# A change to a kernel

A Trainium2 kernel in raw Bass for eight cores. Each change is traced through the code before it is run; then its result is given, and at the end why.

## The inputs

The reference program's inputs, by name, type and shape, before any split over the cores:

~~~text
L0_attn_x: float32 [8, 1024, 256]
L0_attn_Wq_down: float32 [256, 1024]
L0_attn_Wk_down: float32 [256, 1024]
L0_attn_Wv_down: float32 [256, 1024]
L0_attn_Wq_up_c: float32 [64, 8]
L0_attn_Wq_up_e: float32 [64, 8]
L0_attn_Wk_up_c: float32 [64, 8]
L0_attn_Wk_up_e: float32 [64, 8]
L0_attn_Wv_up: float32 [64, 16]
L0_attn_Wc: float32 [256, 256]
L0_ffn_Win: float32 [256, 64]
L0_ffn_bin_: float32 [64]
L0_ffn_W1: float32 [64, 16]
L0_ffn_b1: float32 [64, 16]
L0_ffn_W2: float32 [64, 16]
L0_ffn_b2: float32 [64]
L0_ffn_Wout: float32 [64, 256]
L0_ffn_bout: float32 [256]
L0_c: float32 [8, 256]
L0_wmod: float32 [256, 1536]
L1_attn_W_in: float32 [1024, 256]
L1_attn_conv_w: float32 [512, 4]
L1_attn_conv_b: float32 [512]
L1_attn_A_log: float32 [16]
L1_attn_D: float32 [512]
L1_attn_W_x: float32 [96, 512]
L1_attn_W_dt: float32 [512, 64]
L1_attn_b_dt: float32 [512]
L1_attn_W_out: float32 [256, 512]
L1_ffn_W_exp: float32 [256, 1024]
L1_ffn_b_exp: float32 [1024]
L1_ffn_up_weights: float32 [10, 512, 2, 2]
L1_ffn_up_bias: float32 [1024]
L1_ffn_down_weights: float32 [10, 512, 2, 2]
L1_ffn_W_con: float32 [1024, 256]
L1_ffn_b_con: float32 [256]
L1_ffn_down_bias: float32 [256]
L1_c: float32 [8, 256]
L1_wmod: float32 [256, 1536]
~~~

## The kernel

This version passes the check below. Parts that the changes do not touch are left out, as marked.

~~~python
from contextlib import ExitStack
import concourse.bass as bass
from concourse import mybir
P = 128
ALU = mybir.AluOpType
ACT = mybir.ActivationFunctionType
F32 = mybir.dt.float32
BF16 = mybir.dt.bfloat16
I32 = mybir.dt.int32
AX_X = mybir.AxisListType.X
MASKED = -1e30
LN_EPS = 1e-5
HALF = 512
DONE = 10 ** 6
class Count:
    def __init__(self, sem, per, unit=1):
        self.sem, self.per, self.unit, self.made = sem, per, unit, 0
    def step(self, ins):
        self.made += 1
        ins.then_inc(self.sem, self.unit)
    def at(self, n):
        return n * self.unit
class After:
    def __init__(self, count, before):
        self.sem, self.step, self.count, self.before = count.sem, count.step, count, before
    def at(self, n):
        return self.count.at(self.before + n)
def adaln_kernel(nc, t):
    T, C = t["out"].shape
    H, L, DH, DE = 16, 64, 16, 8
    NT, CT, NH = T // P, C // P, T // HALF
    SCALE = float(DH) ** -0.5
    M, J = 64, 16
    DI, TAPS = t["L1_attn_conv_w"].shape
    R = t["L1_attn_W_dtT"].shape[0]
    S = t["L1_attn_A_log"].shape[0]
    DTL = DI // P
    F = t["L1_ffn_W_expT"].shape[0]
    FT = F // P
    LOW, HIGH = P.bit_length() - 1, FT.bit_length() - 1
    LOW_W = sum(FT * 2 ** (lv + 1) for lv in range(LOW))
# ... lines 42 to 53 stand in the diff
              for h in range(g * HG, (g + 1) * HG) for q in range(half * NT // NH, (half + 1) * NT // NH)
              for a in range(0, (q + 1) * P, HALF)]
    first_part = [min(n for n, part in enumerate(SPARTS) if part[0] == u) for u in range(len(UNITS))]
    parts_to = first_part[1:] + [len(SPARTS)]
# ... lines 58 to 87 stand in the diff
        sems = {}
        def ev(name):
            if name not in sems:
                sems[name] = ctx.enter_context(nc.semaphore(name))
            return sems[name]
        counts = []
        def count(name, per, unit=1):
            counts.append((name, Count(ev(name), per, unit)))
            return counts[-1][1]
        PS = ctx.enter_context(nc.psum_tensor("PS", [P, 8, 512], F32))
        ident = sb("ident", [P, P])
# ... lines 99 to 101 left out
        cos = sb("cos", [P, T])
# ... lines 103 to 109 left out
        w1, b1, w2 = (ffn0_rows[:, 2 + n * J:2 + (n + 1) * J] for n in range(3))
        w_out0 = ffn0_rows[:, 2 + 3 * J:]
        diag_w2 = sb("diag_w2", [P, J, P])
# ... lines 113 to 116 left out
        a_neg = sb("a_neg", [P, S])
# ... lines 118 to 133 left out
        X = sb("X", [P, NT, C])
# ... lines 135 to 137 left out
        mod_tile = sb("mod_tile", [P, 3, 2 * CT])
# ... lines 139 to 146 stand in the diff
        path_half = sb("path_half", [P, T // 2])
        xr_last = sb("xr_last", [P, DTL, TAPS - 1])
        h_last = sb("h_last", [P, S, DTL])
# ... lines 150 to 152 left out
        z_tiles = z_places + [sin[:, n * DI:(n + 1) * DI] for n in range(2)]
        scaled_t = [path_half[:, :], w_v[:, :, :].rearrange("p k c -> p (k c)")]
# ... lines 155 to 162 left out
        def part(at, cols, dt=F32, rows=P):
            words = cols if dt == F32 else cols // 2
            assert at + words <= ARENA, (at, words)
            v = arena[0:rows, at:at + words]
            return v if dt == F32 else v.bitcast(dt)
        at = 0
# ... lines 169 to 176 stand in the diff
        c_bc = path_half[:, :].rearrange("p (l k c) -> p l k c", l=2, k=CT)
# ... lines 178 to 189 left out
        V_COLS = NT * H * (DH + 1)
        v_flat = part(16384, V_COLS + 16)
        v_aug = v_flat[:, 0:V_COLS].rearrange("p (i h d) -> p i h d", i=NT, h=H)
        P_AT = 16384 + V_COLS + 16
        rope_e, rope_r, qk_rest, pieces = [], [], [], []
        for at in (8192, P_AT):
# ... lines 196 to 201 left out
        oT = part(P_AT + P_RING * HALF + NT * C, HALF)
        o_rec = recip[:, :, :].rearrange("p a i -> p (a i)").rearrange("p (i h) -> p i h", h=HG)
        def tiles_at(at, n):
            return [part(at + HALF * i, HALF) for i in range(n)]
# ... lines 206 to 213 left out
        def k_half0(g):
            return tiles_at(8192 + 1024 * g, 2)
        def k_half1(g):
            return tiles_at(12288 + 1024 * g, 2)
        sp_c = [k_half0(0), tiles_at(21504, 2)]
# ... lines 219 to 226 stand in the diff
        gl = [dt_t[0] + dtx[0], [v[:, d, :] for v in h_all for d in range(DTL)]]
        def state(n):
            return h_all[n // DTL % 2][:, n % DTL, :]
# ... lines 230 to 234 left out
            return x.rearrange("(i p) c -> p i c", p=P)[:, half_tiles(h), :]
# ... lines 236 to 242 stand in the diff
        norm_ready = count("norm_ready", 1)
# ... lines 244 to 256 left out
        piece3 = count("piece3", 4)
# ... lines 258 to 274 stand in the diff
            c = count(name, NH * per)
            return [After(c, h * per) for h in range(NH)]
        yT_psum, yT_ready = in_a_row("yT_psum", CT), in_a_row("yT_ready", CT)
# ... lines 278 to 280 left out
        g0_ready = in_a_row("g0_ready", 1)
        ffn0_psum, ffn0_added = in_a_row("ffn0_psum", 2), in_a_row("ffn0_added", 2)
# ... lines 283 to 290 stand in the diff
        dtx_ready = in_a_row("dtx_ready", DTL)
# ... lines 292 to 299 left out
        a_ready = count("a_ready", NH * TILES)
        u_ready = count("u_ready", NH * TILES)
        h_ready = count("h_ready", NH * TILES)
# ... lines 303 to 310 stand in the diff
        yg_ready = count("yg_ready", NT)
# ... lines 312 to 324 left out
        def whole(bank):
            return PS[:, bank, :]
# ... lines 327 to 330 left out
        def due(parts):
            return [[next(steps), steps] for steps in parts]
        def advance(parts, until):
            while True:
                first = min(parts, key=lambda part: part[0])
                if first[0] > until:
                    return
                first[0] = next(first[1], DONE)
        def place(h, p):
            return LATE + p if h else FRONT_AT + F_PACE * p
        def at_scan(n):
            return SCAN_AT + SCAN_STEP * n
# ... lines 343 to 346 left out
        def own_step(engine, eng, ins):
            o = own[engine]
            o.step(ins)
# ... lines 350 to 356 stand in the diff
                if PIECE_OF[m][i] == n:
                    rows = slice(ROWS * e + i, KROWS, 2 * ROWS)
# ... lines 359 to 363 left out
        def _(sp):
# ... lines 365 to 373 left out
            sp.dma_start(cos[:, :], t["cos"]).then_inc(ev("rope_loads"), 16)
# ... lines 375 to 379 left out
            sp.dma_start(ones_d, ones_row).then_inc(ev("ones_out"), 16)
# ... lines 381 to 387 left out
            def wait(c, n):
                sp.wait_ge(c.sem, c.at(n))
# ... lines 390 to 394 left out
            for e in range(2):
                wait(piece3, 3 + e)
# ... lines 397 to 409 stand in the diff
                wait(b_out[h], 1)
                for s in range(S):
# ... lines 412 to 425 left out
        def _(pool):
            pool.memset(ones_row, 1.0).then_inc(ev("ones_row_set"), 1)
            pool.memset(ones_f[:, :], 1.0).then_inc(ev("ones_f_set"), 1)
            pool.memset(ident[:, :], 0.0).then_inc(ev("made"), 1)
            pool.memset(mask_qk[:, :], 0.0).then_inc(ev("made"), 1)
            pool.memset(mask_kq[:, :], 0.0).then_inc(ev("made"), 1)
            pool.memset(slots[:, :, :], MASKED).then_inc(ev("made"), 1)
            pool.wait_ge(ev("made"), 4)
            pool.affine_select(out=ident[:, :], in_=ident[:, :], compare_op=ALU.not_equal, fill=1.0, base=0,
                               pattern=[[-1, P]], channel_multiplier=1).then_inc(ev("made"), 1)
            pool.affine_select(out=mask_qk[:, :], in_=mask_qk[:, :], compare_op=ALU.is_ge, fill=MASKED, base=0,
                               pattern=[[-1, P]], channel_multiplier=1).then_inc(ev("made"), 1)
# ... lines 438 to 440 left out
            pool.tensor_copy(identb[:, :], ident[:, :]).then_inc(ev("made"), 1)
# ... lines 442 to 495 left out
            def wait(c, n):
                pool.wait_ge(c.sem, c.at(n))
# ... lines 498 to 564 left out
            def steps(h):
                for d in range(DTL):
                    yield place(h, 74 + 3 * d)
                    wait(dt_corr[h], d + 1)
                    wait(dt_max[h], d + 1)
                    dt_sum[h].step(pool.tensor_tensor(dt_t[h][d], dt_t[h][d], sp_c[h][d % 2], ALU.add))
                for d in range(DTL):
                    yield place(h, 85 + 0.5 * d)
                    wait(dt_ln[h], d + 1)
                    wait(dt_sum[h], d + 1)
                    dt_ready[h].step(pool.tensor_tensor(dt_t[h][d], dt_t[h][d], sp_e[h][d], ALU.add))
                    wait(dt_ready[h], d + 1)
                    dtx_ready[h].step(pool.tensor_tensor(dtx[h][d], dt_t[h][d], xs[h][:, d, :], ALU.mult))
            def inputs():
                for n in range(NH * TILES):
                    yield at_scan(n) - 3
                    h, s, d = n // TILES, n // DTL, n % DTL
                    if n == 0:
                        wait(s_psum, CHUNKS)
                    if n % TILES < DTL:
                        wait(dtx_ready[h], d + 1)
                    wait(bb_in[s % 2], s // 2 + 1)
                    if n >= URING:
                        wait(h_ready, n - URING + 1)
                    u_ready.step(pool.tensor_tensor(u_r[n % URING], dtx[h][d], bb[s % 2], ALU.mult))
            def last_states():
                for s in range(S):
# ... lines 592 to 598 stand in the diff
            act.dma_start(z_first[:, 4, C:C + 3 * 48], t["up_blocks"]).then_inc(ev("bd_loads"), 16)
            act.wait_ge(ev("c_loaded"), 16)
            A(cT[:, :, :], cT[:, :, :], ACT.Silu).then_inc(ev("c_silu"), 1)
# ... lines 602 to 655 left out
            def wait(c, n):
                act.wait_ge(c.sem, c.at(n))
            def norm_odd(n, h):
                act.wait_ge(ev("mod_b_ready"), 2)
                wait(ln_ready[n][h], 1)
                for i in range(h * TH + 1, (h + 1) * TH, 2):
                    ln_odd[n][h].step(A(normal[n][:, i], X[:, i], ACT.Identity, bias=norm[:, 5, i:i + 1],
                                        scale=norm[:, 4, i:i + 1]))
            def norm_turned(n, h):
                l, kind = n // 2, (n % 2) * 2
# ... lines 666 to 669 left out
            def steps(h):
# ... lines 671 to 691 left out
                for d in range(DTL):
                    yield place(h, 53 + 3 * d)
                    wait(xr_psum[h], d + 1)
                    conv0[h].step(A(xs[h][:, d, :], whole(FRONT[h][d % 2]), ACT.Identity, bias=conv_b[:, d:d + 1],
                                    scale=conv_w[:, d, TAPS - 1:TAPS]))
# ... lines 697 to 700 left out
                yield place(h, 69)
                wait(xd_psum[h], 1)
# ... lines 703 to 710 stand in the diff
                    wait(dt_psum[h], d + 1)
                    dt_abs[h].step(A(e, psum, ACT.Abs, bias=b_dt[:, d:d + 1]))
                    dt_max[h].step(A(dt_t[h][d], psum, ACT.Relu, bias=b_dt[:, d:d + 1]))
                    wait(dt_abs[h], d + 1)
                    dt_exp[h].step(A(e, e, ACT.Exp, scale=-1.0))
                yield place(h, 84)
# ... lines 717 to 728 stand in the diff
                    z_kept.step(A(z_tiles[h * TH + i], whole(FRONT[h][i % 2]), ACT.Copy))
            def probabilities():
                for n in range(CHUNKS):
                    yield chunk_time(n) + 0.6
                    wait(s_psum, n + 1)
                    if n >= P_RING:
                        wait(pv_done, n - P_RING + 1)
                    p_ready.step(A(pT[n % P_RING], whole(S_BANKS[n % 2]), ACT.Exp, scale=SCALE))
            def state_rates():
                yield UP_AT + 10
                act.wait_ge(ev("ssm_loads"), 16 * SSM_LOADS)
                A(a_neg[:, :], a_neg[:, :], ACT.Exp).then_inc(ev("a_exp"), 1)
                act.wait_ge(ev("a_exp"), 1)
# ... lines 742 to 765 stand in the diff
                for i in range(h * TH, (h + 1) * TH):
# ... lines 767 to 792 left out
        def _(dve):
            V = nc.vector
            def own_(ins):
                own_step("dve", dve, ins)
# ... lines 797 to 877 left out
            def wait(c, n):
                dve.wait_ge(c.sem, c.at(n))
# ... lines 880 to 930 left out
            third_piece(3)
# ... lines 932 to 988 stand in the diff
                    wait(psum, p + 1)
                    added.step(V.tensor_tensor(X[:, rows, :], source[:, rows, :], pair(FRONT[h][p]), ALU.add))
# ... lines 991 to 1002 left out
            def steps(h):
# ... lines 1004 to 1008 left out
                wait(r0_used[h], J)
# ... lines 1010 to 1014 left out
                for d in range(DTL):
# ... lines 1016 to 1020 left out
                    for j in range(1, TAPS):
                        tap = conv_w[:, d, TAPS - 1 - j:TAPS - j]
                        ins = V.scalar_tensor_tensor(out=x[:, j:], in0=xr[:, 0:HALF - j], scalar=tap, in1=x[:, j:],
                                                     op0=ALU.mult, op1=ALU.add)
                        if h:
                            ins = V.scalar_tensor_tensor(out=x[:, 0:j], in0=xr_last[:, d, TAPS - 1 - j:], scalar=tap,
# ... lines 1027 to 1029 left out
                    if h == 0:
                        ins = V.tensor_copy(xr_last[:, d, :], xr[:, HALF - TAPS + 1:])
# ... lines 1032 to 1036 left out
                for d in range(DTL):
# ... lines 1038 to 1040 left out
                    if d >= 2:
                        wait(dt_sum[h], d - 1)
                    own_(V.tensor_scalar(c, e, 1.0, -1.0, ALU.add, ALU.add))
                    dt_corr[h].step(V.tensor_tensor(c, e, c, ALU.subtract))
            def scans():
                for n in range(NH * TILES):
                    yield at_scan(n)
                    h, at = divmod(n, TILES)
                    wait(a_ready, n + 1)
                    wait(u_ready, n + 1)
                    if n >= HRING:
                        done = (n - HRING) // DTL + 1
                        wait(h_T, done * TH)
# ... lines 1054 to 1060 stand in the diff
                    for j, i in enumerate(ADDED):
                        yield at_scan((s + 1) * DTL + 1 + i) + 0.1
# ... lines 1063 to 1073 stand in the diff
                    yield after_scan(h, 3 + i) + 0.3
                    n = h * TH + i
# ... lines 1076 to 1092 stand in the diff
                yield after_scan(h, 11.5)
# ... lines 1094 to 1097 left out
            def down_weights():
                for r in range(FT // 2):
                    yield END + 2.0 + r
# ... lines 1101 to 1107 stand in the diff
        def _(pe):
            mm, tr = nc.tensor.matmul, nc.tensor.transpose
# ... lines 1110 to 1115 left out
            pe.wait_ge(ev("made"), MADE)
# ... lines 1117 to 1147 left out
            def wait(c, n):
                pe.wait_ge(c.sem, c.at(n))
# ... lines 1150 to 1206 left out
            def last_weights():
                for r in range(FT // 2):
                    yield END + 1.0 + r
                    if r == 0:
                        pe.wait_ge(ev("up_levels"), HIGH * CT)
                        pe.wait_ge(ev("down_levels"), HIGH * CT)
                        wait(p_ready, CHUNKS)
                    else:
                        pe.wait_ge(ev("w_exp_ready"), r)
                        wait(w_con_ready, r)
                    k, f0 = r // 2, (r % 2) * 4
                    for f in range(4):
                        last = tr(PS[:, S_BANKS[0], f * P:(f + 1) * P], w_rows[:, k, f0 + f, :], ident[:, :])
                    last.then_inc(ev("up_T"), 1)
                    for f in (2 * r, 2 * r + 1):
                        last = mm(PS[:, S_BANKS[1], (f % 2) * C:(f % 2 + 1) * C], path[:, f, :], w_con[:, f, :],
                                  start=True, stop=True)
                    last.then_inc(ev("down_psum"), 1)
# ... lines 1225 to 1230 left out
            def q_tile(rows, h, q):
# ... lines 1232 to 1247 stand in the diff
                    if diag:
                        last = mm(PS[:, bank, z - a - P:z - a], identb[:, :], mask_qk[:, :], start=False, stop=True)
                    smax_psum.step(last)
            def maxima_turned():
# ... lines 1252 to 1263 stand in the diff
                        wait(p_ready, n - 1)
                    for hh in range(HG):
# ... lines 1266 to 1271 left out
            def times_v():
                for n, (u, q, k) in enumerate(CHUNK_OF):
# ... lines 1274 to 1294 stand in the diff
                    wait((ln_even, ln_odd)[i % 2][n][h], (i - h * TH) // 2 + 1)
                    for k in range(CT):
# ... lines 1297 to 1311 stand in the diff
                    pe.wait_ge(ev("w_exp_ready"), FT // 2)
                    wait(w_con_ready, FT // 2)
# ... lines 1314 to 1330 left out
                if h == 0:
                    pe.wait_ge(ev("ffn0_loads"), 16 * 3)
                    pe.wait_ge(ev("diag_ready"), 1)
# ... lines 1334 to 1348 left out
                for i in range(TH):
                    rows, out = slice(M * (i // 2), M * (i // 2) + M), PS[:, FRONT[h][i // 2], (i % 2) * C:(i % 2 + 1) * C]
# ... lines 1351 to 1374 left out
                for d in range(DTL):
# ... lines 1376 to 1380 left out
                    if d >= 2:
                        wait(dt_max[h], d - 1)
                    dt_psum[h].step(mm(whole(FRONT[h][d % 2]), w_dt[:, d * P:(d + 1) * P], x_rows[h][0:R, :],
                                       start=True, stop=True))
                    if d == 0:
                        wait(conv_done[h], DTL)
                        for i in range(TH):
# ... lines 1388 to 1403 stand in the diff
                    for k in range(CT):
                        last = mm(whole(FRONT[h][i % 2]), hT[:, k, r * P:(r + 1) * P], w_in1[:, k, DI:2 * DI],
                                  start=(k == 0), stop=(k == CT - 1))
                    z_psum.step(last)
            def turned_states():
                for s in range(NH * S):
                    for i in range(TH):
                        yield at_scan((s + 1) * DTL + i) + 0.1
                        n = s * TH + i
                        if n == 0:
# ... lines 1414 to 1421 stand in the diff
                            wait(h_ready, s * DTL + d + 1)
# ... lines 1423 to 1441 stand in the diff
                    yield after_scan(h, 4 + i) + 0.5
                    if i < TH:
                        n = h * TH + i
                        wait(yg_ready, n + 1)
# ... lines 1446 to 1476 left out
                for i in range(TH):
                    yield after_scan(h, 39 + 4 * i)
                    wait(f_ready[h], FT)
# ... lines 1480 to 1482 left out
                    mm(out, ones_f[:, :], bias_out1[0:1, :], start=True, stop=False)
                    for f in range(FT):
# ... lines 1485 to 1491 stand in the diff
CORES = 8
# ... lines 1493 to 1527 left out
def kernel(**inputs):
# ... lines 1529 to 1554 left out
    rows = [np.asarray(inputs[f"L0_ffn_{n}"]) for n in ("bin_", "b2", "W1", "b1", "W2", "Wout")]
    rows = np.concatenate([r.reshape(r.shape[0], -1) for r in rows], axis=1)
# ... lines 1557 to 1559 left out
    L, DE = up[0][0].shape
# ... lines 1561 to 1572 left out
    T, DE = x.shape[1], 8
    inv = (1.0 / np.float32(10000.0) ** (np.arange(0, DE, 2, dtype=np.float32) / np.float32(DE))).astype(np.float32)
    angle = (np.arange(T, dtype=np.float32)[:, None] * inv[None, :]).astype(np.float32)
    rows = np.repeat(np.concatenate([angle, angle], axis=1).T, 16, axis=0)
# ... lines 1577 to 1582 left out
~~~

## The check

Each version is built for the chip and then run in the instruction-level simulator with its race detector on. The run must end, and the outputs must be finite and agree with the reference within bounds. A version can fail by a data race, a semaphore race, a deadlock, NaN or inf, wrong values, a read of memory that it has not written, or a refusal by the build. The simulator fills memory that was never written with NaN and refuses most reads of bytes that still belong to an earlier tile.

## Change 1, to the kernel above

~~~diff
--- before.py
+++ after.py
@@ -42,12 +42,13 @@
     PIECES = 3
     PIECE_OF = ((0, 0, 0, 1, 1, 2), (0, 1, 2, 0, 1, 0))
     KROWS = len(PIECE_OF[0]) * DH
-    NEAR = KROWS + PIECES
+    NEG_PIECES = 2
+    NEAR = KROWS + NEG_PIECES
     HG = 4
     UNITS = [(g, half) for half in range(NH) for g in range(H // HG)]
     CHUNK_OF = [(u, q, k) for u, (g, half) in enumerate(UNITS) for q in range(half * NT // NH, (half + 1) * NT // NH)
                 for k in range(q + 1)]
-    CHUNKS, P_RING, S_BANKS, O_BANKS, M_BANKS = len(CHUNK_OF), 8, (0, 1), (2, 3), (4, 5)
+    CHUNKS, P_RING, S_BANKS, O_BANK, M_BANKS = len(CHUNK_OF), 8, (0, 1), 2, (3, 4, 5)
     ends = [n for n, (u, q, k) in enumerate(CHUNK_OF) if k == q and q % 4 == 3]
     begun = [0] + [end + 1 for end in ends[:-1]]
     SPARTS = [(u, h, q, a, min(a + HALF, (q + 1) * P)) for u, (g, half) in enumerate(UNITS)
@@ -58,30 +59,45 @@
     ROWS_OF = HG * NT // NH
     MADE, SSM_LOADS = 8, 9
     TILES = S * DTL
-    HRING, URING, A_BANKS, TURN_BANKS = 2 * DTL, 4, (4, 5), (6, 7)
-    SUMMED, SUM_BANKS = (1, 3), (2, 3)
+    HRING, URING, A_BANKS, TURN_BANKS = 2 * DTL, 4, (2, 3, 4, 5), (6, 7)
+    SCALED = (1, 3)
     XR = R + 2 * S
     TH, QU = NT // NH, HALF // 2
-    ADDED = [i for i in range(TH) if i not in SUMMED]
+    ADDED = [i for i in range(TH) if i not in SCALED]
     FRONT, LAST_BANKS = ((6, 7), (0, 1)), ((0, 1), (4, 5))
     LN_BANKS = {1: FRONT, 2: FRONT, 3: ((0, 1), (6, 7))}
     F_BANKS, DOWN_BANKS = ((0, 1), (0, 1, 2, 3)), ((0, 1), (4, 5, 6, 7))
-    M_PACE, M_UNIT, SECOND = (0.47, 0.95), (10.0, 33.0), 40.0
-    C_PACE, LAG = (0.9, 1.2), 2.4
+    M_PACE, M_UNIT, SECOND = (0.48, 0.93), (9.2, 33.0), 38.0
+    M_EARLY, C_PACE, C_FIRST, LAG = 0.72, (0.85, 1.27), (12.5, 66.0), 2.4
     def max_time(n):
         u = SPARTS[n][0]
         g, half = UNITS[u]
-        return half * SECOND + M_UNIT[half] * g + M_PACE[half] * (n - first_part[u])
+        if u == HG:
+            return SECOND + M_EARLY * (n - first_part[u])
+        return half * (SECOND - 8.0) + M_UNIT[half] * g + M_PACE[half] * (n - first_part[u])
     def unit_time(u):
         return max_time(parts_to[u] - 1) + 0.6
     def chunk_time(n):
         u = CHUNK_OF[n][0]
         g, half = UNITS[u]
-        return half * SECOND + M_UNIT[half] * (g + half) + (5.0 if half else 13.0) + C_PACE[half] * (n - begun[u])
-    VALUES_AT, UP_AT, W2_AT = 1.0, 34.0, 41.0
+        return C_FIRST[half] + M_UNIT[half] * g + C_PACE[half] * (n - begun[u])
+    def out_time(u):
+        return chunk_time(ends[u]) + LAG + 1.0
+    VALUES_AT, UP_AT = 1.0, 34.0
     END = chunk_time(CHUNKS - 1)
-    FRONT_AT, F_PACE, LATE = 56.0, 1.5, END + 5.0
-    SCAN_AT, SCAN_STEP = END + 3.0, 1.60
+    FRONT_AT, F_PACE, LATE = 54.0, 1.47, END + 6.0
+    SCAN_AT, SCAN_STEP = END + 10.5, 1.60
+    m_order = sorted([(max_time(n), 0, n) for n in range(len(SPARTS))]
+                     + [(unit_time(u) + 0.9, 1, u) for u in range(len(UNITS))]
+                     + [(out_time(u) + 2.0, 2, u) for u in range(len(UNITS))])
+    slot_of = {(kind, n): k for k, (at, kind, n) in enumerate(m_order)}
+    def slot_time(kind, n):
+        return m_order[slot_of[kind, n]][0]
+    def fill_time(kind, n):
+        k = slot_of[kind, n]
+        return m_order[k][0] - 1.5 if k < len(M_BANKS) else m_order[k - len(M_BANKS)][0] + 0.6
+    def slot_bank(kind, n):
+        return M_BANKS[slot_of[kind, n] % len(M_BANKS)]
     with ExitStack() as ctx:
         def sb(name, shape, dt=F32):
             return ctx.enter_context(nc.sbuf_tensor(name, shape, dt))
@@ -139,8 +155,7 @@
         norm = sb("norm", [P, 6, NT])
         slots = sb("slots", [P, H * NT, 2])
         negm = sb("negm", [P, ROWS_OF])
-        n_rest = sb("n_rest", [ROWS_OF, P])
-        n_pieces = sb("n_pieces", [ROWS_OF, PIECES, P], BF16)
+        n_pieces = sb("n_pieces", [ROWS_OF, NEG_PIECES, P], BF16)
         ones_f = sb("ones_f", [1, P])
         recip = sb("recip", [P, 2, NT])
         c_t = sb("c_t", [P, NT, S])
@@ -169,8 +184,8 @@
         wT = [part(at + 8 * C * m, 8 * C).rearrange("p (k c) -> p k c", k=8) for m in range(2)]
         at += 2 * 8 * C
         wT.append(w_in1[:, :, :].rearrange("p k n -> p (k n)").rearrange("p (k c) -> p k c", k=8))
-        ones_row = part(at, 384, BF16)
-        at += 192
+        ones_row = part(at, 2 * P, BF16)
+        at += P
         def flat(tile):
             return tile[:, :, :].rearrange("p a n -> p (a n)")
         wmod = ((flat(X)[:, 0:6 * C], flat(w_con)[:, 0:6 * C]), (flat(w_exp)[:, 0:6 * C], low_w[:, 0:6 * C]))
@@ -219,8 +234,8 @@
         x_rows = [part(25232, HALF, rows=XR), part(22672, HALF, rows=XR)]
         dt_t = [q_half1(0) + k_half1(0), tiles_at(0, DTL)]
         dtx = [q_half1(1) + k_half1(1), tiles_at(2048, DTL)]
-        y_s = [k_half0(1), tiles_at(23184, 1) + tiles_at(24720, 1)]
-        bb = k_half0(2)
+        y_s = [k_half0(1) + k_half0(2), tiles_at(23184, 1) + tiles_at(24720, 2) + tiles_at(21504, 1)]
+        bb = [cos[:, n * HALF:(n + 1) * HALF] for n in range(2)]
         u_r = q_half1(2) + k_half0(3)
         h_all = [part(at, DTL * HALF).rearrange("p (d t) -> p d t", d=DTL) for at in (14336, 7168)]
         yg, ygT = tiles_at(19456, 2), [v.rearrange("p (d t) -> p d t", d=DTL) for v in tiles_at(20480, 2)]
@@ -236,7 +251,7 @@
         def dram(name, shape, dt=F32):
             return nc.dram_tensor(name, shape, dt, kind="Internal").ap()
         b_d = dram("b_d", (S, T))
-        ones_d = dram("ones_d", (P, 384), BF16)
+        ones_d = dram("ones_d", (P, NH * NEG_PIECES * 64), BF16)
         x_loaded = [count(f"x_loaded_{h}", 1, 16) for h in range(NH)]
         x_stored = [count(f"x_stored_{n}", 1, 16) for n in range(NT // 2)]
         own = {"dve": count("dve_own", None), "pool": count("pool_own", None)}
@@ -258,17 +273,15 @@
         stacks_in = [count(f"stacks_in_{h}", 4 * len(PIECE_OF[0]) + (h == 0), 16) for h in range(NH)]
         k_ones_in = count("k_ones_in", 1, 16)
         smax_psum = count("smax_psum", len(SPARTS))
-        smax_read = count("smax_read", len(SPARTS))
+        m_read = count("m_read", len(m_order))
         negm_ready = count("negm_ready", len(UNITS))
         negm_T = count("negm_T", len(UNITS))
-        negm_split = count("negm_split", len(UNITS))
-        negm_in = count("negm_in", PIECES * len(UNITS), 16)
+        negm_in = count("negm_in", NEG_PIECES * len(UNITS), 16)
         s_psum = count("s_psum", CHUNKS)
         p_ready = count("p_ready", CHUNKS)
         pv_done = count("pv_done", CHUNKS)
         oT_ready = count("oT_ready", NH * H // HG)
         o_psum = count("o_psum", NH * H // HG)
-        o_read = count("o_read", NH * H // HG)
         gated = count("gated", 3)
         w_con_ready = count("w_con_ready", FT // 2)
         def in_a_row(name, per):
@@ -283,8 +296,7 @@
         xr_psum, conv0, conv_done = in_a_row("xr_psum", DTL), in_a_row("conv0", DTL), in_a_row("conv_done", DTL)
         xs_ready, xd_psum, x_rows_ready = in_a_row("xs_ready", DTL), in_a_row("xd_psum", 1), in_a_row("x_rows_ready", 1)
         c_psum, c_ready = in_a_row("c_psum", 1), in_a_row("c_ready", 1)
-        d_psum, d_read = in_a_row("d_psum", len(ADDED)), in_a_row("d_read", len(ADDED))
-        d_summed = in_a_row("d_summed", len(SUMMED))
+        d_psum, d_read = in_a_row("d_psum", TH), in_a_row("d_read", TH)
         res_psum, x_added = in_a_row("res_psum", 2 * TH), in_a_row("x_added", 2 * TH)
         dt_psum, dt_max, dt_abs, dt_exp = (in_a_row(f"dt_{n}", DTL) for n in ("psum", "max", "abs", "exp"))
         dt_ln, dt_corr, dt_sum, dt_ready = (in_a_row(f"dt_{n}", DTL) for n in ("ln", "corr", "sum", "ready"))
@@ -303,8 +315,8 @@
         h_T = count("h_T", NH * S * TH)
         h_kept = count("h_kept", S)
         y_added = count("y_added", NH * S * len(ADDED))
-        y_scaled = count("y_scaled", NH * S * len(SUMMED))
-        y_summed = count("y_summed", NH * S * len(SUMMED))
+        y_scaled = count("y_scaled", NH * S * len(SCALED))
+        y_summed = count("y_summed", NH * S * len(SCALED))
         z_psum = count("z_psum", NT)
         z_kept = count("z_kept", NT)
         z_ready = count("z_ready", NT)
@@ -350,7 +362,7 @@
             eng.wait_ge(o.sem, o.at(o.made))
         ROWS = len(PIECE_OF[0])
         def ones_of(half):
-            return ones_d.rearrange("a c -> (a c)").rearrange("(a n x) -> a n x", a=NH, n=PIECES)[half]
+            return ones_d.rearrange("a c -> (a c)").rearrange("(a n x) -> a n x", a=NH, n=NEG_PIECES)[half]
         def stack_piece(queue, m, n, e, half):
             stack = (q_st, k_st)[m]
             for i in range(ROWS):
@@ -397,13 +409,13 @@
                 for n in range(PIECES):
                     stack_piece(sp, 1, n, e, 0)
             for u, (g, half) in enumerate(UNITS):
-                wait(negm_split, u + 1)
-                for n in range(PIECES):
+                wait(m_read, slot_of[1, u] + 1)
+                for n in range(NEG_PIECES):
                     row = KROWS + n
                     negm_in.step(sp.dma_start(
                         q_st[row:row + 1, half, g * HG:(g + 1) * HG].rearrange("n h t -> n (h t)"),
                         n_pieces[:, n, :]))
-            wait(s_psum, begun[-1])
+            wait(w_con_ready, FT // 2)
             for h in range(NH):
                 wait(x_rows_ready[h], 1)
                 b_out[h].step(sp.dma_start(b_d[:, half_cols(h)], x_rows[h][R:R + S, :]))
@@ -592,7 +604,18 @@
                     yield at_scan((s + 1) * DTL) + 0.3
                     wait(h_ready, (s + 1) * DTL)
                     h_kept.step(pool.tensor_copy(h_last[:, s, :], h_all[s % 2][:, :, HALF - 1]))
-            advance(due([steps(h) for h in range(NH)] + [inputs(), last_states()]), DONE - 1)
+            def summed_states():
+                for s in range(NH * S):
+                    for j, i in enumerate(SCALED):
+                        yield at_scan((s + 1) * DTL + 3 + i) + 0.2
+                        h, m = s // S, s * len(SCALED) + j
+                        wait(y_scaled, m + 1)
+                        if s % S == 0:
+                            wait(d_read[h], i + 1)
+                        else:
+                            wait(y_summed, m - len(SCALED) + 1)
+                        y_summed.step(pool.tensor_tensor(y_s[h][i], y_s[h][i], scaled_t[j], ALU.add))
+            advance(due([steps(h) for h in range(NH)] + [inputs(), last_states(), summed_states()]), DONE - 1)
         @block.scalar
         def _(act):
             A = nc.scalar.activation
@@ -703,8 +726,7 @@
                 x_rows_ready[h].step(A(x_rows[h], PS[0:XR, FRONT[h][0], :], ACT.Copy))
                 if h:
                     wait(dtx_ready[0], DTL)
-                    wait(d_psum[0], len(ADDED))
-                    wait(d_summed[0], len(SUMMED))
+                    wait(d_psum[0], TH)
                 for d in range(DTL):
                     yield place(h, 71 + 3 * d)
                     psum, e = whole(FRONT[h][d % 2]), sp_e[h][d]
@@ -717,12 +739,14 @@
                 for d in range(DTL):
                     wait(dt_corr[h], d + 1)
                     dt_ln[h].step(A(sp_e[h][d], sp_e[h][d], ACT.Ln, bias=1.0))
-                for n in range(len(ADDED)):
-                    yield place(h, 84.5 + 2 * n)
-                    wait(d_psum[h], n + 1)
-                    d_read[h].step(A(y_s[h][n], whole(FRONT[h][n % 2]), ACT.Copy))
                 for i in range(TH):
-                    yield place(h, 88 + 2 * i)
+                    yield place(h, 84.5 + 1.5 * i)
+                    wait(d_psum[h], i + 1)
+                    if i == TH - 1:
+                        wait(dt_sum[h], DTL)
+                    d_read[h].step(A(y_s[h][i], whole(FRONT[h][i % 2]), ACT.Copy))
+                for i in range(TH):
+                    yield place(h, 90.5 + 1.5 * i)
                     wait(z_psum, h * TH + i + 1)
                     if h == 0 and i == 0:
                         act.wait_ge(ev("down_levels"), HIGH * CT)
@@ -742,24 +766,24 @@
                 A(a_neg[:, :], a_neg[:, :], ACT.Copy, scale=-1.0).then_inc(ev("a_exp"), 1)
             def decays():
                 for n in range(NH * TILES):
-                    yield at_scan(n) - 2
+                    yield at_scan(n) - 4.5
                     h, s, d = n // TILES, n % TILES // DTL, n % DTL
                     if n == 0:
-                        wait(smax_read, len(SPARTS))
+                        wait(m_read, len(m_order))
                         act.wait_ge(ev("a_exp"), 2)
-                    if n >= 2:
-                        wait(h_ready, n - 1)
+                    if n >= len(A_BANKS):
+                        wait(h_ready, n - len(A_BANKS) + 1)
                     if s == 0:
                         wait(dt_ready[h], d + 1)
-                    a_ready.step(A(whole(A_BANKS[n % 2]), dt_t[h][d], ACT.Exp, scale=a_neg[:, s:s + 1]))
+                    a_ready.step(A(whole(A_BANKS[n % len(A_BANKS)]), dt_t[h][d], ACT.Exp, scale=a_neg[:, s:s + 1]))
             def scaled_states():
                 for s in range(NH * S):
-                    for j, i in enumerate(SUMMED):
+                    for j, i in enumerate(SCALED):
                         yield at_scan((s + 1) * DTL + 1 + i)
-                        h, m = s // S, s * len(SUMMED) + j
+                        h, m = s // S, s * len(SCALED) + j
                         wait(h_T, s * TH + i + 1)
                         if s:
-                            wait(y_summed, m - len(SUMMED) + 1)
+                            wait(y_summed, m - len(SCALED) + 1)
                         y_scaled.step(A(scaled_t[j], whole(TURN_BANKS[i % 2]), ACT.Copy,
                                         scale=c_t[:, h * TH + i, s % S:s % S + 1]))
             def tail(h):
@@ -932,57 +956,50 @@
             later_modulations()
             clamp_gates()
             wait(piece3, 4)
-            def spread_w2():
-                dve.wait_ge(ev("made"), MADE)
-                dve.wait_ge(ev("ffn0_loads"), 16 * 3)
-                for j in range(J):
-                    last = V.tensor_scalar(diag_w2[:, j], ident[:, :], w2[:, j:j + 1], None, ALU.mult)
-                last.then_inc(ev("diag_ready"), 1)
+            dve.wait_ge(ev("made"), MADE)
+            dve.wait_ge(ev("ffn0_loads"), 16 * 3)
+            for j in range(J):
+                last = V.tensor_scalar(diag_w2[:, j], ident[:, :], w2[:, j:j + 1], None, ALU.mult)
+            last.then_inc(ev("diag_ready"), 1)
             begins(dve, "attend")
             def row_maxima():
                 for n, (u, h, q, a, z) in enumerate(SPARTS):
                     yield max_time(n)
                     wait(smax_psum, n + 1)
                     row = u * ROWS_OF + h % HG * TH + q % TH
-                    smax_read.step(V.tensor_reduce(slots[:, row, a // HALF:a // HALF + 1],
-                                                   PS[:, M_BANKS[n % 2], 0:z - a], AX_X, ALU.max))
+                    m_read.step(V.tensor_reduce(slots[:, row, a // HALF:a // HALF + 1],
+                                                PS[:, slot_bank(0, n), 0:z - a], AX_X, ALU.max))
             def split_maxima():
                 for u in range(len(UNITS)):
                     yield unit_time(u)
-                    wait(smax_read, parts_to[u])
+                    wait(m_read, slot_of[0, parts_to[u] - 1] + 1)
                     negm_ready.step(V.tensor_reduce(negm[:, :], slots[:, u * ROWS_OF:(u + 1) * ROWS_OF, :],
                                                     AX_X, ALU.max, negate=True))
-                    yield unit_time(u) + 1.2
+                    yield slot_time(1, u)
                     wait(negm_T, u + 1)
                     if u:
-                        wait(negm_in, PIECES * u)
-                    rows = PS[0:ROWS_OF, M_BANKS[1], 0:P]
+                        wait(negm_in, NEG_PIECES * u)
+                    rows = PS[0:ROWS_OF, slot_bank(1, u), 0:P]
                     own_(V.tensor_copy(n_pieces[:, 0], rows))
-                    own_(V.tensor_tensor(n_rest[:, :], rows, n_pieces[:, 0], ALU.subtract))
-                    own_(V.tensor_copy(n_pieces[:, 1], n_rest[:, :]))
-                    negm_split.step(V.tensor_tensor(n_pieces[:, 2], n_rest[:, :], n_pieces[:, 1], ALU.subtract))
+                    m_read.step(V.tensor_tensor(n_pieces[:, 1], rows, n_pieces[:, 0], ALU.subtract))
             def outputs():
                 for u, (g, half) in enumerate(UNITS):
-                    at = chunk_time(ends[u]) + LAG + 1.0
-                    yield at
+                    yield out_time(u)
                     wait(pv_done, ends[u] + 1)
                     if u:
                         wait(o_psum, u)
                     else:
                         wait(stacks_in[1], 4 * ROWS)
-                    oT_ready.step(V.tensor_copy(oT, whole(O_BANKS[u % 2])))
-                    yield at + 2.0
+                    oT_ready.step(V.tensor_copy(oT, whole(O_BANK)))
+                    yield slot_time(2, u)
                     wait(o_psum, u + 1)
-                    o = whole(O_BANKS[u % 2]).rearrange("p (i h d) -> p i h d", i=4, h=HG)
+                    o = whole(slot_bank(2, u)).rearrange("p (i h d) -> p i h d", i=4, h=HG)
                     own_(V.reciprocal(o_rec, o[:, :, :, DH]))
                     for i in range(4):
                         ins = V.tensor_tensor(
                             y_at[:, 4 * half + i, g * HG * DH:(g + 1) * HG * DH].rearrange("p (h d) -> p h d", h=HG),
                             o[:, i, :, 0:DH], o_rec[:, i, :].unsqueeze(2).broadcast_to([P, HG, DH]), ALU.mult)
-                    o_read.step(ins)
-            def w2_diagonals():
-                yield W2_AT
-                spread_w2()
+                    m_read.step(ins)
             def residuals(h, psum, added, source):
                 for p in range(2):
                     rows = slice(h * TH + 2 * p, h * TH + 2 * p + 2)
@@ -1054,7 +1071,7 @@
                         if done <= S:
                             wait(h_kept, done)
                     first = h_last[:, at // DTL, at % DTL:at % DTL + 1] if h else 0.0
-                    h_ready.step(V.tensor_tensor_scan(state(n), whole(A_BANKS[n % 2]), u_r[n % URING], first,
+                    h_ready.step(V.tensor_tensor_scan(state(n), whole(A_BANKS[n % len(A_BANKS)]), u_r[n % URING], first,
                                                       ALU.mult, ALU.add))
             def added_states():
                 for s in range(NH * S):
@@ -1063,11 +1080,11 @@
                         h, m = s // S, s * len(ADDED) + j
                         wait(h_T, s * TH + i + 1)
                         if s % S == 0:
-                            wait(d_read[h], j + 1)
+                            wait(d_read[h], i + 1)
                         else:
                             wait(y_added, m - len(ADDED) + 1)
-                        y_added.step(V.scalar_tensor_tensor(out=y_s[h][j], in0=whole(TURN_BANKS[i % 2]),
-                                                            scalar=c_t[:, h * TH + i, s % S:s % S + 1], in1=y_s[h][j],
+                        y_added.step(V.scalar_tensor_tensor(out=y_s[h][i], in0=whole(TURN_BANKS[i % 2]),
+                                                            scalar=c_t[:, h * TH + i, s % S:s % S + 1], in1=y_s[h][i],
                                                             op0=ALU.mult, op1=ALU.add))
             def tail(h):
                 for i in range(TH):
@@ -1076,17 +1093,13 @@
                     if n == 0:
                         wait(dt_ready[1], DTL)
                     wait(z_ready, n + 1)
-                    if i in SUMMED:
-                        j = SUMMED.index(i)
-                        wait(y_summed, ((h + 1) * S - 1) * len(SUMMED) + j + 1)
-                        y = whole(SUM_BANKS[j])
+                    if i in SCALED:
+                        wait(y_summed, ((h + 1) * S - 1) * len(SCALED) + SCALED.index(i) + 1)
                     else:
-                        j = ADDED.index(i)
-                        wait(y_added, ((h + 1) * S - 1) * len(ADDED) + j + 1)
-                        y = y_s[h][j]
+                        wait(y_added, ((h + 1) * S - 1) * len(ADDED) + ADDED.index(i) + 1)
                     if n >= 2:
                         wait(ygT_psum, n - 1)
-                    yg_ready.step(V.tensor_tensor(yg[i % 2], y, z_tiles[n], ALU.mult))
+                    yg_ready.step(V.tensor_tensor(yg[i % 2], y_s[h][i], z_tiles[n], ALU.mult))
                 for i in range(TH):
                     yield after_scan(h, 7 + i)
                     add_residuals(h, 0, i, LAST_BANKS[h][1])
@@ -1101,7 +1114,7 @@
                     dve.wait_ge(ev("down_psum"), r + 1)
                     w_con_ready.step(V.tensor_tensor(w_con[:, 2 * r:2 * r + 2, :], pair(S_BANKS[1]),
                                                      gates[:, 3:4, :].broadcast_to([P, 2, C]), ALU.mult))
-            advance(due([row_maxima(), split_maxima(), outputs(), w2_diagonals(), down_weights()]
+            advance(due([row_maxima(), split_maxima(), outputs(), down_weights()]
                         + [steps(h) for h in range(NH)] + [scans(), added_states()] + [tail(h) for h in range(NH)]),
                     DONE - 1)
         @block.tensor
@@ -1232,16 +1245,12 @@
                 return q_st[0:rows, q // TH, h, q % TH * P:(q % TH + 1) * P]
             def scores_for_max():
                 for n, (u, h, q, a, z) in enumerate(SPARTS):
-                    yield max_time(n) - 0.8
+                    yield fill_time(0, n)
                     if n == first_part[HG]:
                         wait(stacks_in[1], 4 * ROWS)
-                    if n in first_part and u:
-                        wait(smax_read, n - 1)
-                    elif n - 1 in first_part and u:
-                        wait(negm_split, u)
-                    elif n >= 2:
-                        wait(smax_read, n - 1)
-                    bank = M_BANKS[n % 2]
+                    k, bank = slot_of[0, n], slot_bank(0, n)
+                    if k >= len(M_BANKS):
+                        wait(m_read, k - len(M_BANKS) + 1)
                     diag = z == (q + 1) * P
                     last = mm(PS[:, bank, 0:z - a], q_tile(KROWS, h, q), k_st[0:KROWS, a // HALF, h, 0:z - a],
                               start=True, stop=not diag)
@@ -1252,12 +1261,13 @@
                 for u in range(len(UNITS)):
                     yield unit_time(u) + 0.4
                     wait(negm_ready, u + 1)
-                    negm_T.step(tr(PS[0:ROWS_OF, M_BANKS[1], 0:P], negm[:, :], ident[:, :]))
+                    wait(m_read, slot_of[1, u] - len(M_BANKS) + 1)
+                    negm_T.step(tr(PS[0:ROWS_OF, slot_bank(1, u), 0:P], negm[:, :], ident[:, :]))
             def scores():
                 for n, (u, q, k) in enumerate(CHUNK_OF):
                     yield chunk_time(n)
                     if n in begun:
-                        wait(negm_in, PIECES * (u + 1))
+                        wait(negm_in, NEG_PIECES * (u + 1))
                         if u == HG:
                             wait(k_ones_in, 1)
                     if n >= 2:
@@ -1274,21 +1284,22 @@
                     yield chunk_time(n) + LAG
                     if n == 0:
                         wait(v_ready, NT)
-                    if n in begun and u >= 2:
-                        wait(o_read, u - 1)
+                    if n in begun and u:
+                        wait(oT_ready, u)
                     wait(p_ready, n + 1)
                     for hh in range(HG):
                         v, r = (k * H + UNITS[u][0] * HG + hh) * (DH + 1), 32 * hh
-                        last = mm(PS[r:r + 32, O_BANKS[u % 2], (q % 4) * P:(q % 4 + 1) * P], v_flat[:, v:v + 32],
+                        last = mm(PS[r:r + 32, O_BANK, (q % 4) * P:(q % 4 + 1) * P], v_flat[:, v:v + 32],
                                   pT[n % P_RING][:, hh * P:(hh + 1) * P], start=(k == 0), stop=(k == q),
                                   tile_position=(0, r))
                     pv_done.step(last)
             def outputs_turned():
                 for u in range(len(UNITS)):
-                    yield chunk_time(ends[u]) + LAG + 2.0
+                    yield out_time(u) + 1.0
                     wait(oT_ready, u + 1)
+                    wait(m_read, slot_of[2, u] - len(M_BANKS) + 1)
                     for i in range(4):
-                        last = tr(PS[:, O_BANKS[u % 2], i * P:(i + 1) * P], oT[:, i * P:(i + 1) * P], ident[:, :])
+                        last = tr(PS[:, slot_bank(2, u), i * P:(i + 1) * P], oT[:, i * P:(i + 1) * P], ident[:, :])
                     o_psum.step(last)
             def norm_half(n, h):
                 for i in range(h * TH, (h + 1) * TH):
@@ -1297,15 +1308,15 @@
                         last = tr(PS[:, LN_BANKS[n][h][k], (i - h * TH) * P:(i - h * TH + 1) * P],
                                   normal[n][:, i, k * P:(k + 1) * P], ident[:, :])
                 ln_xT[n][h].step(last)
-            def d_times_x(out, h, i, alone):
+            def d_times_x(out, h, i):
                 for d in range(DTL):
                     last = mm(out[:, d * P:(d + 1) * P], xs[h][:, d, i * P:(i + 1) * P], d_all[:, d * P:(d + 1) * P],
-                              start=alone, stop=alone)
+                              start=True, stop=True)
                 return last
             def steps(h):
                 cols = half_cols(h)
                 yield place(h, 1)
-                wait(o_read, HG * (h + 1))
+                wait(m_read, slot_of[2, HG * (h + 1) - 1] + 1)
                 if h == 0:
                     pe.wait_ge(ev("up_copied"), FT // 2 + 1)
                 else:
@@ -1388,16 +1399,19 @@
                             last = tr(PS[:, FRONT[h][1], i * 2 * S:(i + 1) * 2 * S], x_rows[h][R:XR, i * P:(i + 1) * P],
                                       ident[R:XR, R:XR])
                         c_psum[h].step(last)
-                for n, i in enumerate(ADDED):
-                    yield place(h, 83 + 2 * n)
-                    if h == 0 and n == 0:
+                for i in range(TH):
+                    yield place(h, 83 + 1.5 * i)
+                    if h == 0 and i == 0:
                         pe.wait_ge(ev("diag_d_ready"), 1)
-                    wait(dt_max[h], DTL - 1 + n)
-                    d_psum[h].step(d_times_x(whole(FRONT[h][n % 2]), h, i, True))
+                    if i < 2:
+                        wait(dt_max[h], DTL - 1 + i)
+                    else:
+                        wait(d_read[h], i - 1)
+                    d_psum[h].step(d_times_x(whole(FRONT[h][i % 2]), h, i))
                 for i in range(TH):
-                    yield place(h, 87 + 2 * i)
+                    yield place(h, 89 + 1.5 * i)
                     if i < 2:
-                        wait(d_read[h], i + 1)
+                        wait(d_read[h], TH - 1 + i)
                     else:
                         wait(z_kept, h * TH + i - 1)
                     r = h * TH + i
@@ -1414,8 +1428,8 @@
                             wait(z_kept, TH)
                         if n >= 2:
                             before, was = divmod(n - 2, TH)
-                            if was in SUMMED:
-                                wait(y_scaled, before * len(SUMMED) + SUMMED.index(was) + 1)
+                            if was in SCALED:
+                                wait(y_scaled, before * len(SCALED) + SCALED.index(was) + 1)
                             else:
                                 wait(y_added, before * len(ADDED) + ADDED.index(was) + 1)
                         for d in range(DTL):
@@ -1423,19 +1437,6 @@
                             last = tr(PS[:, TURN_BANKS[i % 2], d * P:(d + 1) * P],
                                       state(s * DTL + d)[:, i * P:(i + 1) * P], ident[:, :])
                         h_T.step(last)
-            def summed_states():
-                for s in range(NH * S):
-                    for j, i in enumerate(SUMMED):
-                        yield at_scan((s + 1) * DTL + 2 + i) + 0.2
-                        h, m, bank = s // S, s * len(SUMMED) + j, whole(SUM_BANKS[j])
-                        wait(y_scaled, m + 1)
-                        if s == 0:
-                            wait(o_read, len(UNITS))
-                        elif s == S:
-                            wait(yg_ready, i + 1)
-                        y_summed.step(mm(bank, ident[:, :], scaled_t[j], start=(s % S == 0), stop=(s % S == S - 1)))
-                        if s % S == 0:
-                            d_summed[h].step(d_times_x(bank, h, i, False))
             def tail(h):
                 turn_bank, out_bank = LAST_BANKS[h]
                 for i in range(TH + 2):
@@ -1485,7 +1486,7 @@
                         last = mm(out, gl[h][f][:, i * P:(i + 1) * P], w_con[:, f, :], start=False, stop=(f == FT - 1))
                     res_psum[h].step(last)
             advance(due([values(), up_products(), scores_for_max(), maxima_turned(), scores(), times_v(), outputs_turned(),
-                         last_weights()] + [steps(h) for h in range(NH)] + [turned_states(), summed_states()]
+                         last_weights()] + [steps(h) for h in range(NH)] + [turned_states()]
                         + [tail(h) for h in range(NH)]), DONE - 1)
         wrong = {n: c.made for n, c in counts if c.per is not None and c.made != c.per}
         assert not wrong, wrong
~~~

### Trace

**1. Inventory of the hunks, in order.**
- Constants: `NEG_PIECES = 2`, so `NEAR` is 98. `O_BANK` is 2, `M_BANKS` is (3,4,5), `A_BANKS` is (2,3,4,5). `SUM_BANKS` goes. New pacing, `m_order`, `slot_of`, `fill_time`.
- `n_rest` goes, `n_pieces` has two planes, `ones_row` has 256 bf16 columns, `ones_d` is (128,256).
- `y_s` has four tiles per half. `bb` moves into `cos`.
- Counts: `m_read` replaces `smax_read`, `negm_split`, `o_read`. `d_psum` and `d_read` grow to `TH`.
- SP: negm DMAs wait on `m_read`; the b loop waits on `w_con_ready`.
- Pool: new `summed_states`.
- ACT: d/z evacuation and `decays` change.
- DVE: the w2 diagonals move before attend; maxima, outputs, scan and tail change.
- PE: fills, turns, outputs, d and z products change; `summed_states` goes.

**2. Sizes of the ones and negm pieces.** `ones_d` holds 128·256 = 32768 elements. `ones_of` divides by 2 halves and 2 pieces, giving 8192 = 16·512, one full `k_st` row. `ones_row` takes 128 words and `at += P` matches. `n_pieces[:, n, :]` is 16·128 = 2048 elements, and the q_st row slice is 4·512 = 2048. The counts agree. Are two bf16 pieces accurate enough? The value is one shift per query row, shared by numerator and denominator, and `o_rec` divides it out. The loss of the third piece cancels.

**3. The slot order.** `SPARTS` has 16 parts per unit in half 0 and 32 in half 1: 192 in all. `first_part` is 0,16,32,48,64,96,128,160. `m_order` has 192+8+8 = 208 entries. Does DVE increment `m_read` in that order?
- `max_time`: u0 0 to 7.2, u1 9.2 to 16.4, u2 18.4 to 25.6, u3 27.6 to 34.8, u4 38 to 60.32, u5 63 to 91.83, u6 96 to 124.83, u7 129 to 157.83.
- Split slots: 8.7, 17.9, 27.1, 36.3, 61.82, 93.33, 126.33, 159.33.
- `out_time`: 23.55, 32.75, 41.95, 51.15, 101.15, 134.15, 167.15, 200.15; their slots are 2.0 later.

Every generator yields rising times, and `advance` takes the minimum, ties by list position, which equals the kind numbers 0,1,2. DVE yields the same floats that were sorted. Increment k+1 is therefore slot k. The total made is 192+8+8, as declared.

**4. Bank reuse in M_BANKS.** Slot k uses bank `M_BANKS[k % 3]`, and its PE writer waits `m_read` ≥ k−2, which is the read of slot k−3. First trips: slots 0 to 2 have no wait; slot 3 waits 1. Middle: u2's part 14 is slot 48, output u0 is slot 49 (25.55), part 15 is slot 50 (25.6), split u2 is slot 51. PE turns output 49 after `m_read` ≥ 47, fills 50 after 48, and turns 51 after 49. Last: output u7 is slot 207 and waits 205. The output slot increments on the last of its multiplies, the split slot on its final subtract, so all reads of the bank are behind each increment. DVE is strict FIFO.

**5. Can these waits form a cycle?** A fill is at t(k−3)+0.6. For slot 50 that is 25.24, before 25.6; for slot 68, 34.44, before 34.8. Output 49 is turned at 24.55 and needs slot 46, read at 24.16. Output u3 is turned at 52.15 and needs slot time 51.68. Output u4 needs 100.65 before 102.15. Each wait points to an earlier time.

The fill of u4's first part moves to 35.35 and waits `stacks_in[1]`. DVE already waits for the same count in `outputs` at 23.55, before anything of that time depends on u4. No cycle.

**6. Single O_BANK.** PE starts unit u after `wait(oT_ready, u)`. `chunk_time(begun[1])` + LAG = 24.1 against `out_time(0)` 23.55; u5 is 101.4 against 101.15; u7 is 167.4 against 167.15. The copy into `oT` waits `o_psum` ≥ u, so the former `oT` has been turned. The order holds for both buffers.

**7. negm pieces.** SP waits `m_read` ≥ slot+1. Piece 0 is completed by `own_`, which waits; piece 1 carries the increment. The next unit waits `negm_in` ≥ 2u before overwriting. The subtract takes one PSUM and one SBUF operand, legal for VectorE.

**8. A_BANKS.** ACT waits `m_read` ≥ 208 at END+6 = 202.75; DVE makes it at 202.15. The last copy from bank 2 precedes it on DVE. For n ≥ 4 it waits `h_ready` ≥ n−3: n = 4 needs scan 0, the reader of the same bank. Scan and decay both index `n % 4`. `F_BANKS[1]` and `LAST_BANKS[1]` include banks 2 to 5, but tail 1 depends on `yg_ready`, `y_added`, `h_T` and then all scans.

**9. d and z products.** PE i = 2,3 wait `d_read` 1,2: same bank. z i = 0,1 wait `d_read` 3,4, the tiles in FRONT banks 0 and 1. Paces: PE 83, 84.5, 86, 87.5; ACT 84.5, 86, 87.5, 89. No wait points forward.

**10. New y_s tiles.** `y_s[0][2:4]` is at 10240..11264, `k_half0(2)`. Could u6's scores still read it? ACT waits `d_psum[0]` ≥ 3, placed on PE at 180.4, after u6's last scores at 163.75, and matmuls complete in order. `y_s[1][3]` at 21504 is `sp_c[1][0]`; ACT waits `dt_sum[1]` ≥ `DTL` first. `y_s[1][2]` at 25232 is `x_rows[0]`, also read by the `b_out[0]` DMA. Before time 287.25+, ACT has waited in `decays` for `h_ready`, which follows `u_ready`, `bb_in` and `b_out[0]`. That closes the DMA read too.

**11. Pool sums.** `wait(y_scaled, m + 1)`, then `d_read` (i+1) at the first s of each half, else `y_summed` ≥ m−1. For s = 1, j = 0, m = 2 waits 1. ACT overwrites `scaled_t[j]` only after the same `y_summed` m−1. Both operands are SBUF, so Pool may take them. Tail waits `((h+1)*S-1)*2 + index + 1`, the last sum of that tile; the total NH·S·2 matches. Pool waits directly on no count of the DVE tail, so a cycle is unlikely.

**12. bb in cos.** `cos` is T = 1024 columns: two tiles of 512. The rope is finished before the third pieces SP waits for. Whether other views lie over `cos` is in left-out lines. FT is 8 (`f0` = 0 or 4, r < 4), so `w_con_ready` ≥ 4 comes at END+5, before the inputs at END+7.5, and it also puts every `path` read of `last_weights` behind it. No printed reader of `cos` comes later.

**13. Moved diagonals.** DVE now waits `ffn0_loads` ≥ 48 before attend. The issuing lines are left out, as are earlier users of bank 3 before attend. Nothing printed makes those loads depend on attend.

**14. Weighing.** No printed line yields a fault. The riskiest new access is the three-bank ring shared by three kinds of reader; `wait(m_read, k - len(M_BANKS) + 1)` with DVE's order equal to `m_order` closes it. The remaining risk is the moved `ffn0_loads` wait and the aliases of `cos` and 21504 in unseen lines. The forecast is a pass.

Verdict before the run: it passes the check (chance of passing: 83 in 100).

### Result

The version passed the check. It also gave the right result on a Trainium2 chip.

## Why change 1 passed

A near version deadlocked:

~~~text
DeadlockException: Deadlock detected!
simulate(): machine quiescent with 7 timeline(s) still parked — deadlock:
  Core 0: PE waits for SP, SP waits for DVE, DVE waits for PE.
  Core 0: PE is stuck at I-5317 (EventSemaphore, just before kernel.py:1275): negm_in (Sem130) is 128 and must be >= 160. SP I-115 (DMACopy, kernel.py:413) would add 16, but SP is stuck at it; 7 more instructions would add to it.
  Core 0: SP is stuck at I-115 (DMACopy, kernel.py:413): m_read (Sem127) is 103 and must be >= 105. DVE I-2886 (TensorReduce, kernel.py:968) would add 1, but DVE is stuck at it; 104 more instructions would add to it.
[cut]
~~~

From that version to this one:

~~~diff
--- before.py
+++ after.py
@@ -69,9 +69,11 @@
     F_BANKS, DOWN_BANKS = ((0, 1), (0, 1, 2, 3)), ((0, 1), (4, 5, 6, 7))
     M_PACE, M_UNIT, SECOND = (0.48, 0.93), (9.2, 33.0), 38.0
-    C_PACE, C_FIRST, LAG = (0.85, 1.27), (12.5, 64.0), 2.4
+    M_EARLY, C_PACE, C_FIRST, LAG = 0.72, (0.85, 1.27), (12.5, 66.0), 2.4
     def max_time(n):
         u = SPARTS[n][0]
         g, half = UNITS[u]
-        return half * SECOND + M_UNIT[half] * g + M_PACE[half] * (n - first_part[u])
+        if u == HG:
+            return SECOND + M_EARLY * (n - first_part[u])
+        return half * (SECOND - 8.0) + M_UNIT[half] * g + M_PACE[half] * (n - first_part[u])
     def unit_time(u):
         return max_time(parts_to[u] - 1) + 0.6
@@ -84,6 +86,6 @@
     VALUES_AT, UP_AT = 1.0, 34.0
     END = chunk_time(CHUNKS - 1)
-    FRONT_AT, F_PACE, LATE = 54.0, 1.47, END + 5.0
-    SCAN_AT, SCAN_STEP = END + 3.0, 1.60
+    FRONT_AT, F_PACE, LATE = 54.0, 1.47, END + 6.0
+    SCAN_AT, SCAN_STEP = END + 10.5, 1.60
     m_order = sorted([(max_time(n), 0, n) for n in range(len(SPARTS))]
                      + [(unit_time(u) + 0.9, 1, u) for u in range(len(UNITS))]
~~~

The new ring works only if each engine's fixed order never places a wait ahead of work it needs. The place that failed in the near version is PE's `wait(negm_in, NEG_PIECES * (u + 1))` at the start of a unit's scores.

In the near version, u4's maxima ran from 38.0 to 66.83, but its scores began at 64.0. Slot 103, the last part (66.83), is filled at 64.04 + 0.6 = 64.64, behind the scores wait on PE. Slot 102 is filled at 63.71. DVE can therefore make exactly 103 reads, the printed `m_read`. SP needs slot 104 + 1 = 105, and PE needs 10·16 = 160 of `negm_in` but has 4·2·16 = 128. That is the printed PE, SP, DVE cycle.

In this version `M_EARLY` ends u4's maxima at 60.32 and its split at 61.82, before 66.0. `SECOND - 8.0` puts the later splits at 93.33, 126.33 and 159.33, before scores at 99, 132 and 165.

A second cycle was likely behind the first (not run): with `SCAN_AT` at END+3, ACT would wait for all 208 reads at END−1.5, before the last probabilities at END+0.6. Now it waits at END+6, after the last read at END+5.4.

The deciding rule comes from the code's `advance` order and is confirmed by the message.

The trace in hindsight. The forecast was right. Steps 3 to 5 decided it: slot order, bank reuse and fill times, whose numbers all recount correctly. Step 5 closed the cycle question with "Each wait points to an earlier time" after testing fills and turns only. The scores' wait on `negm_in`, where the near version stopped, was never set against the split slots, although step 3 lists them. Step 8 did test the other tight wait, 202.75 against 202.15. The result settles the doubts of steps 12 and 13, which rested on left-out lines about views over `cos` and the `ffn0_loads` wait; the correct output on the chip is consistent with both.

To carry over. When fixed time stamps set each engine's issue order, place every cross-engine wait, including one that returns through a DMA queue, against the stamps of all the work it needs. Here that is the last fill and split of a unit against the first score of that unit.
